# A change to a kernel

A Trainium2 kernel in raw Bass. Each change is traced through the code before it is run; then its result is given, and at the end why.

## The kernel

This version passes the check below. Parts that the changes do not touch are left out, as marked.

~~~python
import concourse.bass as bass
from concourse import mybir
from contextlib import ExitStack
def conv_attn_hybrid_kernel(nc, x, norm_w, norm_b, wq, bq, wk, bk, wv, bv_rows, wo, bo,
                            l1_wqT, l1_bq, l1_wkvT, l1_bkv_rows, router_w, router_b_rows,
                            expert_w, expert_b3, c_ident, c_center, c_mean, c_group, c_sel, c_lower,
                c_edges, out):
    fp32, bf16, fp16, i32 = mybir.dt.float32, mybir.dt.bfloat16, mybir.dt.float16, mybir.dt.int32
    ALU = mybir.AluOpType
    ACT = mybir.ActivationFunctionType
    AX = mybir.AxisListType
    B, C, N = x.shape
    P = 128
    T = 512
    NCH = N // T
    KT = N // P
    GROUP_CH = 4
    NP = KT // 2
    E = router_w.shape[1]
    GPARTS = 3
    NB = N // 256
    GN_EPS = LN_EPS = 1e-5
# ... lines 23 to 32 stand in the diff
        def sb(name, shape, dt=fp32):
            return ctx.enter_context(nc.sbuf_tensor(name, shape, dt))
        def pb(name, shape):
            return ctx.enter_context(nc.psum_tensor(name, shape, fp32))
        def sem(name):
            return ctx.enter_context(nc.semaphore(name))
        ident = sb("ident", [P, P])
        identb = sb("identb", [P, P], bf16)
        center = sb("center", [P, P])
        meancol = sb("meancol", [P, 1])
        group = sb("group", [P, P])
# ... lines 44 to 49 stand in the diff
        wkv1_s = sb("wkv1_s", [P, 2 * P])
        cols = sb("cols", [P, 6])
        gw_c, gb_c, bq_c, bk_c, bo_c, bq1_c = (cols[:, i:i + 1] for i in range(6))
        bv_s = sb("bv_s", [P, P])
        bkv1_s = sb("bkv1_s", [P, 2 * P])
        rw_s = sb("rw_s", [P, E])
        rb_s = sb("rb_s", [P, E])
        ew_s = sb("ew_s", [P, E, P])
        eb_s = sb("eb_s", [E * GPARTS, P])
# ... lines 59 to 61 left out
        vs = sb("vs", [P, KT, P])
        st = sb("st", [P, NP, 2 * T])
        self32 = st[0:E * GPARTS, NP - 1, 0:E * P]
        wabs = st[:, 0, 0:2 * P].rearrange("p (a n) -> p a n", a=2)
        bstats = sb("bstats", [P, NCH, 6])
        chst = sb("chst", [P, 2])
        gst = sb("gst", [P, 2])
# ... lines 69 to 88 left out
        rsm = [sb(f"rsm{k}", [P, 4, 4]) for k in range(2)]
# ... lines 90 to 98 left out
        lg, ex, em, gt, gr = (sb(n, [P, 4, E]) for n in ("lg", "ex", "em", "gt", "gr"))
        lm, es, er = (sb(n, [P, 4]) for n in ("lm", "es", "er"))
        above, equal = (sb(n, [P, 4, E * E]) for n in ("above", "equal"))
        rank = sb("rank", [P, 4, E])
        g24 = sb("g24", [P, 4, GPARTS * E], bf16)
        gT = sb("gT", [GPARTS * E, T], bf16)
        gTf = sb("gTf", [GPARTS * E, T])[:, :]
        zg = sb("zg", [P, 2, T])
        ob = sb("ob", [P, T])
        SB = 3
        psS = pb("psS", [P, SB, T])
# ... lines 110 to 112 left out
        ps1 = pb("ps1", [P, T])
        ps2 = pb("ps2", [P, T])
        consts_loaded, consts_made, x_loaded = sem("consts_loaded"), sem("consts_made"), sem("x_loaded")
# ... lines 116 to 118 left out
        prep_step, group_summed, h_ready = sem("prep_step"), sem("group_summed"), sem("h_ready")
        q_made, k_made, v_made = sem("q_made"), sem("k_made"), sem("v_made")
        high_parts, low_parts, v_stored = sem("high_parts"), sem("low_parts"), sem("v_stored")
        scores_ready, scores_copied, max_taken, shifted = (
            sem(n) for n in ("scores_ready", "scores_copied", "max_taken", "shifted"))
# ... lines 124 to 130 left out
        centered, center_copied, squared, var_ready, rsqrt_step, ln_diag, ln_spread, normed = (
            [sem(f"{n}{k}") for k in range(2)] for n in
            ("centered", "center_copied", "squared", "var_ready", "rsqrt_step", "ln_diag", "ln_spread", "normed"))
# ... lines 134 to 136 left out
        window_scaled, attended, t1_ready, logits_made, gate_step, exps_made = (
            sem(n) for n in ("window_scaled", "attended", "t1_ready", "logits_made", "gate_step", "exps_made"))
        gates_turned, gates_stored, gate_spread, gated, expert_done, result_ready, stored = (
            sem(n) for n in ("gates_turned", "gates_stored", "gate_spread", "gated", "expert_done",
                             "result_ready", "stored"))
        block = ctx.enter_context(nc.Block())
        n_const = [0]
        def walk(eng, prepare, first_scores, chunk, step):
            def image(b, n0, first=False, last=False):
                first_scores(b, n0)
                stage = (lambda what: None) if last else (lambda what: what)
                if first:
                    for c in range(NCH - 2):
                        chunk(b, c, c, c % 2, 2, stage("statistics") if c == 1 else None)
                else:
                    chunk(b, 0, n0, 0, 2, None)
                    chunk(b, 1, n0 + 1, 1, 2, stage("statistics"))
                    with eng.Fori(1, NCH // 2 - 1) as twos:
# ... lines 155 to 157 left out
                chunk(b, NCH - 2, n0 + NCH - 2, 0, 1, stage("normalise"))
                chunk(b, NCH - 1, n0 + NCH - 1, 1, 0, stage("project"))
            prepare()
            image(0, 0, first=True)
            with eng.Fori(1, B - 1) as b:
                image(b, b * NCH)
            image(B - 1, (B - 1) * NCH, last=True)
            for n in range(B * NCH, B * NCH + LAG):
                for j in range(-1, NP + 1):
                    step(n, n % NCH, n % 2, j)
        def has(n, lag):
            return not isinstance(n, int) or lag <= n < B * NCH + lag
        def tile_in_image(c, back):
            return (c - back) % NCH if isinstance(c, int) else c - back
        @block.sync
        def _(sp):
            def const(dst, src):
                sp.dma_start(dst, src).then_inc(consts_loaded, 16)
                n_const[0] += 16
            for i, v in enumerate((norm_w, norm_b, bq, bk, bo, l1_bq)):
                const(cols[:, i:i + 1], v)
            for dst, src in ((group, c_group), (wq_s, wq), (wk_s, wk), (wv_s, wv), (bv_s, bv_rows)):
# ... lines 180 to 192 left out
            def store(m, b, j):
                sp.wait_ge(result_ready, m + 1)
# ... lines 195 to 206 left out
            def image(b, n0, first=False, last=False):
                for c in range(NCH):
                    load_residual(n0 + c, b, c)
                    if not first or c >= LAG:
                        store(n0 + c - LAG, b if c >= LAG else b - 1, (c - LAG) % NCH)
                if not last:
                    next_x(b + 2)
            image(0, 0, first=True)
            with sp.Fori(1, B - 2) as b:
                image(b, b * NCH)
            for b in range(B - 2, B):
                image(b, b * NCH, last=True)
            for m in range(B * NCH - LAG, B * NCH):
# ... lines 220 to 229 stand in the diff
                nc.gpsimd.tensor_tensor(dgn[:, :, :], ident[:, :].unsqueeze(1).to_broadcast([P, 4, P]),
                                        rsm[k][:, 3, :].unsqueeze(2).to_broadcast([P, 4, P]),
                                        ALU.mult).then_inc(ln_diag[k], 1)
            def add_rows(n, j):
                pool.wait_ge(probs_ready, NP * n + j + 1)
                if j == 1:
                    if not (isinstance(n, int) and n == 0):
                        pool.wait_ge(sums_ready, n)
                    a = st[:, 0, :]
                else:
                    pool.wait_ge(rows_added, NP * n + j - 1)
                    a = rs[:, :]
                nc.gpsimd.tensor_tensor(rs[:, :], a, st[:, j, :], ALU.add).then_inc(rows_added, 1)
            def fold_rows(n):
                pool.wait_ge(rows_added, NP * n + NP - 1)
                nc.gpsimd.tensor_tensor(rs[:, 0:T], rs[:, 0:T], rs[:, T:2 * T], ALU.add).then_inc(rows_added, 1)
            def mask_edges(m):
                pool.wait_ge(l1_kv_stored, 2 * m + 2)
                for s in (0, 1):
                    last = nc.gpsimd.tensor_tensor(v3[:, :, 2 * s, :], v3[:, :, 1, :],
                                                   edges[:, s, :].unsqueeze(2).to_broadcast([P, 4, P]), ALU.mult)
# ... lines 251 to 261 stand in the diff
                        add_rows(n, j)
                    side(n, c, par, j)
# ... lines 264 to 269 stand in the diff
            act.wait_ge(consts_loaded, CONSTS)
            nc.scalar.activation(sel[:, :, :].rearrange("p a n -> p (a n)"), self32, ACT.Copy).then_inc(consts_made, 1)
            nc.scalar.activation(identb[:, :], ident[:, :], ACT.Copy).then_inc(consts_made, 1)
            nc.scalar.activation(wabs[:, 0, :], wq_s[:, :], ACT.Abs).then_inc(abs_made, 1)
            nc.scalar.activation(wabs[:, 1, :], wk_s[:, :], ACT.Abs).then_inc(abs_made, 1)
            nc.scalar.activation(cabs[:, :], cols[:, 0:4], ACT.Abs).then_inc(abs_made, 1)
            act.wait_ge(setup_step, SETUP_STEPS)
            def normalise(b, t):
                if t == 0:
                    act.wait_ge(prep_step, PREP_STEPS * b + PREP_STEPS)
# ... lines 280 to 285 left out
            def prepare():
                for t in range(NCH):
                    normalise(0, t)
                    if t:
                        high_part(0, t - 1, kh, k_made, 0, bk_c)
                        high_part(0, t - 1, qh, q_made, 1, bq_c)
# ... lines 292 to 298 stand in the diff
                nc.scalar.activation(st[:, k // 2, (k % 2) * T:(k % 2 + 1) * T], psS[:, k % SB, :],
                                     ACT.Copy).then_inc(scores_copied, 1)
            def exponentiate(n, j):
                act.wait_ge(shifted, NP * n + j + 1)
                nc.scalar.activation(st[:, j, :], st[:, j, :], ACT.Exp, scale=sc[:, :]).then_inc(probs_ready, 1)
            def first_scores(b, n0):
                for k in range(KT):
# ... lines 306 to 319 left out
            def exp_logits(m):
                act.wait_ge(gate_step, GATE_STEPS * m + 3)
                nc.scalar.activation(ex[:, :, :], em[:, :, :], ACT.Exp).then_inc(exps_made, 1)
            def store_gates(m):
                act.wait_ge(gates_turned, m + 1)
                nc.scalar.activation(gT[:, :], ps2[0:GPARTS * E, 0:T // 2].bitcast(bf16), ACT.Copy).then_inc(gates_stored, 1)
                act.wait_ge(gates_stored, 2 * m + 1)
                nc.scalar.activation(gTf, gT[:, :], ACT.Copy).then_inc(gates_stored, 1)
            def copy_heads(n):
                act.wait_ge(pv_done, NP * n + NP)
                nc.scalar.activation(osb[:, :], psO[:, :], ACT.Copy).then_inc(heads_copied, 1)
            def side(n, c, par, j):
                if has(n, 1):
                    if j == 2:
                        ln_center(0, n - 1)
                    if j == 6:
                        l1_query(n - 1, 1 - par)
                if has(n, 2):
                    if j == 12:
                        scale_window(n - 2, tile_in_image(c, 2), min(n, B * NCH) if isinstance(n, int) else n)
# ... lines 340 to 348 stand in the diff
                    exponentiate(n, j)
                for j in range(NP):
                    if ahead:
                        copy_scores(n + 1, 2 * j)
                        copy_scores(n + 1, 2 * j + 1)
                    side(n, c, par, j)
                    if j + 3 < NP:
                        exponentiate(n, j + 3)
                    if stage == "normalise" and 4 <= j < 4 + NCH:
                        normalise(b + 1, j - 4)
                    if stage == "project" and j % 2 == 0:
                        high_part(b + 1, j // 2, kh, k_made, 0, bk_c)
                        high_part(b + 1, j // 2, qh, q_made, 1, bq_c)
                copy_heads(n)
            walk(act, prepare, first_scores, chunk, side)
        @block.vector
# ... lines 365 to 386 stand in the diff
                    nonlocal k
                    ins.then_inc(setup_step, 1)
                    k += 1
                    dve.wait_ge(setup_step, k)
                dve.wait_ge(abs_made, 3)
                link(v.scalar_tensor_tensor(most[:, :], cabs[:, 0:1], XHAT_MAX, cabs[:, 1:2], ALU.mult, ALU.add))
                dve.wait_ge(bounds_made, 1)
                link(v.tensor_tensor(bound[:, :], ps0[:, 0:2], cabs[:, 2:4], ALU.add))
                dve.wait_ge(bounds_turned, 1)
                link(v.tensor_reduce(amr[:, :], ps0[0:2, 0:P], AX.X, ALU.max))
                link(v.tensor_scalar(amd[:, :], ident[0:2, 0:2], amr[:, :], None, ALU.mult))
                dve.wait_ge(bounds_shared, 1)
                link(v.tensor_scalar(ag[:, :], ps0[:, 0:2], 1e-15, 1.0 / TOP, ALU.max, ALU.mult))
                link(v.reciprocal(ipw[:, :], ag[:, :]))
                link(v.tensor_scalar(pw[:, :].bitcast(i32), ipw[:, :].bitcast(i32), 0x7F800000, None, ALU.bitwise_and))
                link(v.reciprocal(ipw[:, :], pw[:, :]))
                link(v.tensor_scalar(sc[:, :], ipw[:, 0:1], ipw[:, 1:2], float(C) ** -0.5, ALU.mult, ALU.mult))
                link(v.tensor_scalar(wq_s[:, :], wq_s[:, :], pw[:, 0:1], None, ALU.mult))
                link(v.tensor_scalar(wk_s[:, :], wk_s[:, :], pw[:, 1:2], None, ALU.mult))
                link(v.tensor_scalar(bq_c, bq_c, pw[:, 0:1], None, ALU.mult))
                link(v.tensor_scalar(bk_c, bk_c, pw[:, 1:2], None, ALU.mult))
                assert k == SETUP_STEPS, k
# ... lines 409 to 411 left out
            def prep_chain(b, k0):
                def link(ins):
                    ins.then_inc(prep_step, 1)
                    link.k += 1
                    dve.wait_ge(prep_step, PREP_STEPS * b + link.k)
                link.k = k0
                return link
            def tile_statistics(b, t):
                if t == 0:
                    dve.wait_ge(x_loaded, 16 * NCH * (b + 1))
                v.bn_stats(bstats[:, t, :], h[:, t * T:(t + 1) * T]).then_inc(prep_step, 1)
            def channel_statistics(b):
                dve.wait_ge(prep_step, PREP_STEPS * b + NCH)
                v.memset(gsm[:, 7:8], 0.0)
                link = prep_chain(b, NCH)
                link(v.bn_aggr(chst[:, :], bstats[:, :, :].rearrange("p a n -> p (a n)")))
                v.scalar_tensor_tensor(chst[:, 1:2], chst[:, 0:1], chst[:, 0:1], chst[:, 1:2], ALU.mult,
# ... lines 429 to 442 stand in the diff
                v.tensor_scalar(s[6], s[4], -1.0, None, ALU.mult).then_inc(prep_step, 1)
                assert link.k + 1 == PREP_STEPS, link.k
            def low_part(b, t, i, dst, high, bank, bias):
                tile = slice(t * T, (t + 1) * T)
                dve.wait_ge(high_parts, 2 * (NCH * b + t) + i + 1)
                v.scalar_tensor_tensor(dst[:, tile], psS[:, bank, :], bias, high[:, tile], ALU.add,
                                       ALU.subtract).then_inc(low_parts, 1)
            def store_values(b, t):
                dve.wait_ge(v_made, NCH * b + t + 1)
                v.tensor_tensor(vs[:, 4 * t:4 * t + 4, :], psS[:, 2, :].rearrange("p (a n) -> p a n", a=4),
                                bv_s[:, :].unsqueeze(1).to_broadcast([P, 4, P]), ALU.add).then_inc(v_stored, 1)
# ... lines 454 to 456 left out
            def prepare():
                clear_window()
                for t in range(NCH):
                    tile_statistics(0, t)
                channel_statistics(0)
                copy_group_statistics(0)
                group_norm(0)
                for t in range(NCH):
# ... lines 465 to 471 stand in the diff
                    dve.wait_ge(max_taken, KT * n + k)
                    v.tensor_tensor(acc[:, :], psS[:, k % SB, :], acc[:, :], ALU.max).then_inc(max_taken, 1)
            def diagonal(dst, col):
                return v.tensor_tensor(dst[:, :, :], ident[:, :].unsqueeze(1).to_broadcast([P, 4, P]),
                                       col.unsqueeze(2).to_broadcast([P, 4, P]), ALU.mult)
            def query_maxima(n):
                dve.wait_ge(max_turned, n + 1)
                v.tensor_reduce(mq[:, :].unsqueeze(2), ps1[:, :].rearrange("p (a n) -> p a n", a=4), AX.X,
# ... lines 480 to 484 left out
            def invert_sums(n):
                dve.wait_ge(sums_ready, n + 1)
                v.reciprocal(rl[:, :], ps2[:, 0:4]).then_inc(sums_inverted, 1)
# ... lines 488 to 491 left out
            def norm_heads(n):
                dve.wait_ge(sums_spread, n + 1)
                dve.wait_ge(heads_copied, n + 1)
                v.tensor_tensor(osb[:, :], ps2[:, :], osb[:, :], ALU.mult).then_inc(heads_normed, 1)
            def residual(n, par):
                dve.wait_ge(heads_mixed, n + 1)
                dve.wait_ge(residual_loaded, 16 * (n + 1))
                v.scalar_tensor_tensor(tt[:, par, :], ps1[:, :], bo_c, xr[:, :], ALU.add,
                                       ALU.add).then_inc(layer0_out, 1)
# ... lines 501 to 506 stand in the diff
            def first_scores(b, n0):
# ... lines 508 to 520 stand in the diff
            def l1_keys_values(m, i):
                dve.wait_ge(l1_kv_made, 2 * m + i + 1)
                kv = ps0[:, :].rearrange("p (a n) -> p a n", a=2)
                v.tensor_tensor(k3[:, 2 * i:2 * i + 2, :], kv[:, :, 0:P],
                                bkv1_s[:, 0:P].unsqueeze(1).to_broadcast([P, 2, P]), ALU.add)
                v.tensor_tensor(v3[:, 2 * i:2 * i + 2, 1, :], kv[:, :, P:2 * P],
                                bkv1_s[:, P:2 * P].unsqueeze(1).to_broadcast([P, 2, P]), ALU.add).then_inc(l1_kv_stored, 1)
            def add_windows(m, j, i):
# ... lines 529 to 533 left out
                v.tensor_tensor(have, ps0[:, 0:2 * P], have, ALU.add).then_inc(window_added, 1)
                v.tensor_copy(mst[:, bass.ds(slot + 2 * P, P)], ps0[:, 2 * P:3 * P]).then_inc(window_added, 1)
            def l1_residual(m, par):
                dve.wait_ge(attended, m + 1)
                if not (isinstance(m, int) and m == 0):
                    dve.wait_ge(result_ready, m)
                v.tensor_tensor(t1[:, :], ps0[:, :], tt[:, par, :], ALU.add).then_inc(t1_ready, 1)
            def gate_chain(m, k0):
                def link(ins):
                    ins.then_inc(gate_step, 1)
                    link.k += 1
                    dve.wait_ge(gate_step, GATE_STEPS * m + link.k)
                link.k = k0
                return link
            def gate_logits(m):
                dve.wait_ge(logits_made, m + 1)
                link = gate_chain(m, 0)
# ... lines 551 to 558 stand in the diff
                last = v.tensor_tensor(equal[:, :, :].rearrange("p a (e n) -> p a e n", e=E), other, own, ALU.is_equal)
                link(last)
# ... lines 561 to 570 stand in the diff
                link(v.reciprocal(er[:, :], es[:, :]))
                link(v.tensor_tensor(gt[:, :, :], gt[:, :, :], er[:, :].unsqueeze(2).to_broadcast([P, 4, E]), ALU.mult))
                link(v.tensor_copy(g24[:, :, 0:E], gt[:, :, :]))
                link(v.tensor_tensor(gr[:, :, :], gt[:, :, :], g24[:, :, 0:E], ALU.subtract))
                link(v.tensor_copy(g24[:, :, E:2 * E], gr[:, :, :]))
                v.tensor_tensor(g24[:, :, 2 * E:3 * E], gr[:, :, :], g24[:, :, E:2 * E],
                                ALU.subtract).then_inc(gate_step, 1)
                assert link.k + 1 == GATE_STEPS, link.k
            def gate_input(m, e):
                dve.wait_ge(gate_spread, E * m + e + 1)
                if e >= 2:
                    dve.wait_ge(expert_done, E * m + e - 1)
                v.tensor_tensor(zg[:, e % 2, :], ps2[:, :], z[:, :], ALU.mult).then_inc(gated, 1)
            def result(m):
                dve.wait_ge(expert_done, E * m + E)
                if not (isinstance(m, int) and m == 0):
                    dve.wait_ge(stored, 16 * m)
                v.tensor_tensor(ob[:, :], ps1[:, :], t1[:, :], ALU.add).then_inc(result_ready, 1)
            def side(n, c, par, j):
                if has(n, 1):
                    if j == -1:
                        invert_sums(n - 1)
                    if j == 0:
                        norm_heads(n - 1)
# ... lines 595 to 601 stand in the diff
                        l1_keys_values(n - 1, j - 7)
# ... lines 603 to 623 stand in the diff
                side(n, c, par, -1)
                shift(n, 2)
                side(n, c, par, 0)
                shift(n, 3)
                for j in range(NP):
                    if ahead:
                        take_max(n + 1, 2 * j)
                        take_max(n + 1, 2 * j + 1)
                    if 0 < j < NP - 1:
                        side(n, c, par, j)
                    if j + 4 < NP:
                        shift(n, j + 4)
                    if stage == "statistics":
                        if j < NCH:
# ... lines 638 to 644 stand in the diff
                    if stage == "project":
                        if j == 0:
                            clear_window()
                        if j % 2 == 0:
                            low_parts_of(b + 1, j // 2)
                        else:
                            store_values(b + 1, j // 2)
                if ahead:
                    query_maxima(n + 1)
                side(n, c, par, NP - 1)
            walk(dve, prepare, first_scores, chunk, side)
        @block.tensor
# ... lines 657 to 663 stand in the diff
                last = mm(ps0[:, i:i + 1], wabs[:, i, :], most[:, :], start=True, stop=True)
            last.then_inc(bounds_made, 1)
            pe.wait_ge(setup_step, 2)
            mm(ps0[0:2, 0:P], bound[:, :], ident[:, :], start=True, stop=True).then_inc(bounds_turned, 1)
# ... lines 668 to 678 stand in the diff
                pe.wait_ge(h_ready, i + 1)
                if t:
                    pe.wait_ge(low_parts, 2 * i - 1)
                mm(psS[:, 0, :], wk_s[:, :], h[:, tile], start=True, stop=True).then_inc(k_made, 1)
                if t:
                    pe.wait_ge(low_parts, 2 * i)
                mm(psS[:, 1, :], wq_s[:, :], h[:, tile], start=True, stop=True).then_inc(q_made, 1)
            def project_values(b, t):
                if t:
                    pe.wait_ge(v_stored, NCH * b + t)
                for u in range(4):
                    last = mm(psS[:, 2, u * P:(u + 1) * P], h[:, t * T + u * P:t * T + (u + 1) * P],
# ... lines 691 to 705 stand in the diff
                mm(dst, kh[:, key], qh[:, qs], start=True, stop=False)
                mm(dst, kh[:, key], ql[:, qs], start=False, stop=False)
                mm(dst, kl[:, key], qh[:, qs], start=False, stop=True).then_inc(scores_ready, 1)
            def values(n, j):
                pe.wait_ge(probs_ready, NP * n + j + 1)
                if j == 0 and not (isinstance(n, int) and n == 0):
                    pe.wait_ge(heads_copied, n)
                for u in range(2):
                    last = mm(psO[:, :], vs[:, 2 * j + u, :], st[:, j, u * T:(u + 1) * T],
                              start=(j == 0 and u == 0), stop=(j == NP - 1 and u == 1))
                last.then_inc(pv_done, 1)
            def turn_max(n):
                pe.wait_ge(max_taken, KT * n + KT)
                for u in range(4):
                    last = nc.tensor.transpose(ps1[:, u * P:(u + 1) * P], acc[:, u * P:(u + 1) * P], ident[:, :])
                last.then_inc(max_turned, 1)
            def spread_max(n):
                pe.wait_ge(max_diag, n + 1)
                mm(psM[:, :], ones[:, :], dgm[:, :, :].rearrange("p a n -> p (a n)"), start=True,
                   stop=True).then_inc(max_spread, 1)
            def sum_rows(n):
                pe.wait_ge(rows_added, NP * n + NP)
                for u in range(4):
                    last = mm(ps2[:, u:u + 1], rs[:, u * P:(u + 1) * P], ones[:, 0:1], start=True, stop=True)
                last.then_inc(sums_ready, 1)
            def spread_sums(n):
                pe.wait_ge(sums_diag, n + 1)
                mm(ps2[:, :], ones[:, :], dgl[:, :, :].rearrange("p a n -> p (a n)"), start=True,
                   stop=True).then_inc(sums_spread, 1)
            def mix_heads(n):
                pe.wait_ge(heads_normed, n + 1)
                mm(ps1[:, :], wo_s[:, :], osb[:, :], start=True, stop=True).then_inc(heads_mixed, 1)
            def first_scores(b, n0):
                pe.wait_ge(low_parts, 2 * NCH * b + 2 * NCH)
                pe.wait_ge(v_stored, NCH * b + NCH)
                for k in range(KT):
                    scores(n0, 0, k, True)
                turn_max(n0)
                for k in range(SB):
                    scores(n0 + 1, 1, k)
                spread_max(n0)
            def ln_center(k, m, src, ready):
# ... lines 748 to 750 left out
                mm(ps0[:, :], center[:, :], src, start=True, stop=True).then_inc(centered[k], 1)
            def ln_variance(k, m):
                pe.wait_ge(squared[k], m + 1)
                for u in range(4):
                    last = mm(ps0[:, u:u + 1], sq[:, u * P:(u + 1) * P], meancol[:, :], start=True, stop=True)
                last.then_inc(var_ready[k], 1)
            def ln_spread_rsqrt(k, m):
                pe.wait_ge(ln_diag[k], m + 1)
                mm(ps0[:, :], ones[:, :], dgn[:, :, :].rearrange("p a n -> p (a n)"), start=True,
                   stop=True).then_inc(ln_spread[k], 1)
            def l1_queries(m):
                pe.wait_ge(normed[0], m + 1)
                mm(ps0[:, :], wq1_s[:, :], y[:, :], start=True, stop=True).then_inc(l1_q_made, 1)
            def l1_keys_values(m, i):
# ... lines 765 to 767 left out
                for u in range(2):
                    last = mm(ps0[:, 2 * u * P:2 * (u + 1) * P], y[:, (2 * i + u) * P:(2 * i + u + 1) * P],
                              wkv1_s[:, :], start=True, stop=True)
                last.then_inc(l1_kv_made, 1)
            def l1_block(m, i):
# ... lines 773 to 775 left out
                for u in range(2):
                    last = mm(ps0[:, 0:3 * P], k3[:, 2 * i + u, :],
                              v3[:, 2 * i + u, :, :].rearrange("p a n -> p (a n)"), start=(u == 0), stop=(u == 1))
                last.then_inc(block_summed, 1)
            def l1_attend(m, par):
                pe.wait_ge(window_scaled, m + 1)
                pe.wait_ge(l1_q_stored, m + 1)
                for i in range(2):
                    last = mm(ps0[:, 2 * i * P:2 * (i + 1) * P], mcur[:, i, :], q1[:, par, 2 * i * P:2 * (i + 1) * P],
                              start=True, stop=True)
                last.then_inc(attended, 1)
            def router(m):
                pe.wait_ge(normed[1], m + 1)
                pe.wait_ge(heads_normed, min(m + LAG, B * NCH) if isinstance(m, int) else m + LAG)
                for u in range(4):
                    last = mm(ps2[:, u * E:(u + 1) * E], z[:, u * P:(u + 1) * P], rw_s[:, :], start=True, stop=True)
                last.then_inc(logits_made, 1)
            def turn_gates(m):
                pe.wait_ge(gate_step, GATE_STEPS * m + GATE_STEPS)
                dst = ps2[0:GPARTS * E, 0:T // 2].bitcast(bf16)
                for u in range(4):
                    last = nc.tensor.transpose(dst[:, u * P:(u + 1) * P], g24[:, u, :], identb[:, :])
                last.then_inc(gates_turned, 1)
            def expert_bias(m):
                pe.wait_ge(gates_stored, 2 * m + 2)
                mm(ps1[:, :], eb_s[:, :], gTf, start=True, stop=False)
            def spread_gate(m, e):
                if e:
                    pe.wait_ge(gated, E * m + e)
                mm(ps2[:, :], sel[:, e, :], gT[:, :], start=True, stop=True).then_inc(gate_spread, 1)
            def expert(m, e):
                pe.wait_ge(gated, E * m + e + 1)
                mm(ps1[:, :], ew_s[:, e, :], zg[:, e % 2, :], start=False, stop=(e == E - 1)).then_inc(expert_done, 1)
            def heads(n, j):
                if has(n, 1):
                    if j == 0:
                        spread_sums(n - 1)
                    if j == 1:
# ... lines 814 to 832 stand in the diff
                        ln_center(0, n - 1, tt[:, 1 - par, :], layer0_out)
                    if j == 3:
                        ln_variance(0, n - 1)
                    if j == 5:
                        ln_spread_rsqrt(0, n - 1)
                    if j == 6:
# ... lines 839 to 843 left out
                if has(n, 2):
                    if j == 13:
                        l1_attend(n - 2, par)
                    if j == 14:
                        ln_center(1, n - 2, t1[:, :], t1_ready)
                    if j == 15:
                        ln_variance(1, n - 2)
# ... lines 851 to 866 stand in the diff
                        else:
                            project_values(b + 1, j // 2)
                if ahead:
                    turn_max(n + 1)
                if ahead == 2:
                    for k in range(SB):
# ... lines 873 to 878 stand in the diff
                side(n, c, par, j)
            walk(pe, prepare, first_scores, chunk, drain)
def kernel(**inputs):
    import numpy as np
    import concourse.bacc as bacc
    from concourse.bass_utils import run_bass_kernel_spmd
# ... lines 885 to 894 left out
    group = np.zeros((c, c), f)
    for g in range(0, c, 4):
        group[g:g + 4, g:g + 4] = 0.25
# ... lines 898 to 909 left out
    arrays = {
# ... lines 911 to 923 left out
        "c_mean": np.full((128, 1), 1.0 / c, f), "c_group": group,
# ... lines 925 to 932 left out
~~~

## The check

Each version is built for the chip and then run in the instruction-level simulator with its race detector on. The run must end, and the outputs must be finite and agree with the reference within bounds. A version can fail by a data race, a semaphore race, a deadlock, NaN or inf, wrong values, a read of memory that it has not written, or a refusal by the build. The simulator fills memory that was never written with NaN and refuses most reads of bytes that still belong to an earlier tile.

## Change 1, to the kernel above

~~~diff
--- before.py
+++ after.py
@@ -23,10 +23,10 @@
     XHAT_MAX = float(GROUP_CH * N) ** 0.5
     TOP = 32768.0
     RSQRT_SEED = float(0x5F3759DF)
-    RSQRT_STEPS = 12
+    RSQRT_STEPS = 16
     LAG = 3
     SETUP_STEPS = 13
-    PREP_STEPS = NCH + 19
+    PREP_STEPS = NCH + 23
     GATE_STEPS = 15
     ctx = ExitStack()
     with ctx:
@@ -44,6 +44,7 @@
         ones = sb("ones", [P, P])
         sel = sb("sel", [E * GPARTS, E, P], bf16)
         lower = sb("lower", [P, E * E])
+        halves = sb("halves", [P, 4])
         edges = sb("edges", [P, 2, 4])
         wq_s, wk_s, wv_s, wo_s = (sb(n, [P, P]) for n in ("wq_s", "wk_s", "wv_s", "wo_s"))
         wq1_s = sb("wq1_s", [P, P])
@@ -220,10 +221,31 @@
                 store(m, m // NCH, m % NCH)
             sp.wait_ge(stored, 16 * B * NCH)
         CONSTS = n_const[0]
+        def rsqrt_seed(eng, s, step, base, k):
+            eng.tensor_scalar(s[1].bitcast(i32), s[0].bitcast(i32), 1, None, ALU.logical_shift_right).then_inc(step, 1)
+            eng.wait_ge(step, base + k + 1)
+            eng.tensor_scalar(s[3].bitcast(i32), s[1].bitcast(i32), -1.0, RSQRT_SEED, ALU.mult, ALU.add).then_inc(step, 1)
+            eng.tensor_scalar(s[0], s[0], -0.5, None, ALU.mult).then_inc(step, 1)
+            return k + 3
+        def rsqrt_newton(eng, s, step, base, k, halves):
+            for _ in range(3):
+                eng.wait_ge(step, base + k)
+                eng.tensor_tensor(s[1], s[3], s[3], ALU.mult).then_inc(step, 1)
+                eng.wait_ge(step, base + k + 1)
+                eng.tensor_tensor(s[2], s[1], s[0], ALU.mult).then_inc(step, 1)
+                eng.wait_ge(step, base + k + 2)
+                eng.tensor_tensor(s[1], s[2], halves, ALU.add).then_inc(step, 1)
+                eng.wait_ge(step, base + k + 3)
+                eng.tensor_tensor(s[3], s[3], s[1], ALU.mult).then_inc(step, 1)
+                k += 4
+            return k
         @block.gpsimd
         def _(pool):
             nc.gpsimd.memset(ones[:, :], 1.0).then_inc(consts_made, 1)
-            def ln_diagonal(k, m):
+            nc.gpsimd.memset(halves[:, :], 1.5).then_inc(consts_made, 1)
+            def ln_rsqrt(k, m):
+                s = [rsm[k][:, i, :] for i in range(4)]
+                assert rsqrt_newton(nc.gpsimd, s, rsqrt_step[k], RSQRT_STEPS * m, 4, halves[:, :]) == RSQRT_STEPS
                 pool.wait_ge(rsqrt_step[k], RSQRT_STEPS * m + RSQRT_STEPS)
                 if not (isinstance(m, int) and m == 0):
                     pool.wait_ge(ln_spread[k], m)
@@ -251,11 +273,11 @@
                 last.then_inc(edges_masked, 1)
             def side(n, c, par, j):
                 if j == 4 and has(n, 1):
-                    ln_diagonal(0, n - 1)
+                    ln_rsqrt(0, n - 1)
                 if j == 9 and has(n, 1):
                     mask_edges(n - 1)
                 if j == NP and has(n, 2):
-                    ln_diagonal(1, n - 2)
+                    ln_rsqrt(1, n - 2)
             def chunk(b, c, n, par, ahead, stage):
                 for j in range(NP):
                     if j:
@@ -264,6 +286,7 @@
                 fold_rows(n)
                 side(n, c, par, NP)
             pool.wait_ge(consts_loaded, CONSTS)
+            pool.wait_ge(consts_made, 4)
             walk(pool, lambda: None, lambda b, n0: None, chunk, side)
         @block.scalar
         def _(act):
@@ -292,7 +315,7 @@
                 high_part(0, NCH - 1, kh, k_made, 0, bk_c)
                 high_part(0, NCH - 1, qh, q_made, 1, bq_c)
             def copy_scores(n, k):
-                act.wait_ge(scores_ready, KT * n + k + 1)
+                act.wait_ge(max_taken, KT * n + k + 1)
                 if not (isinstance(n, int) and n == 0):
                     act.wait_ge(pv_done, NP * (n - 1) + k // 2 + 1)
                     act.wait_ge(rows_added, NP * (n - 1) + max(k // 2, 1))
@@ -340,9 +363,9 @@
                     if j == 14:
                         ln_center(1, n - 2)
                 if has(n, 3):
-                    if j == 1:
+                    if j == 2:
                         exp_logits(n - 3)
-                    if j == 4:
+                    if j == 5:
                         store_gates(n - 3)
             def chunk(b, c, n, par, ahead, stage):
                 for j in range(3):
@@ -365,22 +388,7 @@
         def _(dve):
             v = nc.vector
             dve.wait_ge(consts_loaded, CONSTS)
-            def rsqrt(s, step, base, k0):
-                def link(ins):
-                    ins.then_inc(step, 1)
-                    link.k += 1
-                    dve.wait_ge(step, base + link.k)
-                link.k = k0
-                link(v.tensor_scalar(s[1].bitcast(i32), s[0].bitcast(i32), 1, None, ALU.logical_shift_right))
-                link(v.tensor_scalar(s[3].bitcast(i32), s[1].bitcast(i32), -1.0, RSQRT_SEED, ALU.mult, ALU.add))
-                for i in range(3):
-                    link(v.tensor_tensor(s[1], s[3], s[3], ALU.mult))
-                    link(v.scalar_tensor_tensor(s[2], s[1], -0.5, s[0], ALU.mult, ALU.mult))
-                    last = v.scalar_tensor_tensor(s[3], s[2], 1.5, s[3], ALU.add, ALU.mult)
-                    if i < 2:
-                        link(last)
-                last.then_inc(step, 1)
-                return link.k + 1
+            dve.wait_ge(consts_made, 4)
             def setup():
                 k = 0
                 def link(ins):
@@ -429,14 +437,15 @@
                                        ALU.add).then_inc(prep_step, 1)
             def copy_group_statistics(b):
                 dve.wait_ge(group_summed, b + 1)
-                v.tensor_copy(gst[:, :], ps1[:, 0:2]).then_inc(prep_step, 1)
+                v.tensor_copy(gst[:, :], ps2[:, 0:2]).then_inc(prep_step, 1)
             def group_norm(b):
                 dve.wait_ge(prep_step, PREP_STEPS * b + NCH + 3)
                 link = prep_chain(b, NCH + 3)
                 s = [gsm[:, i:i + 1] for i in range(8)]
                 link(v.scalar_tensor_tensor(s[4], gst[:, 0:1], gst[:, 0:1], gst[:, 1:2], ALU.mult, ALU.subtract))
                 link(v.tensor_scalar(s[0], s[4], -1.0, GN_EPS, ALU.mult, ALU.add))
-                link.k = rsqrt(s, prep_step, PREP_STEPS * b, link.k)
+                link.k = rsqrt_seed(v, s, prep_step, PREP_STEPS * b, link.k)
+                link.k = rsqrt_newton(v, s, prep_step, PREP_STEPS * b, link.k, halves[:, 0:1])
                 dve.wait_ge(prep_step, PREP_STEPS * b + link.k)
                 link(v.tensor_tensor(s[5], s[3], gw_c, ALU.mult))
                 link(v.scalar_tensor_tensor(s[4], gst[:, 0:1], s[5], gb_c, ALU.mult, ALU.subtract))
@@ -465,7 +474,7 @@
                     low_parts_of(0, t)
                     store_values(0, t)
             def take_max(n, k):
-                dve.wait_ge(scores_copied, KT * n + k + 1)
+                dve.wait_ge(scores_ready, KT * n + k + 1)
                 if k == 0:
                     v.tensor_copy(acc[:, :], psS[:, k % SB, :]).then_inc(max_taken, 1)
                 else:
@@ -501,6 +510,7 @@
             def shift(n, j):
                 if j == 0:
                     dve.wait_ge(max_spread, n + 1)
+                dve.wait_ge(scores_copied, KT * n + 2 * j + 2)
                 pair = st[:, j, :].rearrange("p (a n) -> p a n", a=2)
                 v.tensor_tensor(pair, pair, psM[:, :].unsqueeze(1).to_broadcast([P, 2, T]),
                                 ALU.subtract).then_inc(shifted, 1)
@@ -508,13 +518,12 @@
                 for k in range(KT):
                     take_max(n0, k)
                 query_maxima(n0)
-            def ln_rsqrt(k, m):
+            def ln_variance(k, m):
                 dve.wait_ge(var_ready[k], m + 1)
                 s = [rsm[k][:, i, :] for i in range(4)]
-                base = RSQRT_STEPS * m
                 v.tensor_scalar(s[0], ps0[:, 0:4], LN_EPS, None, ALU.add).then_inc(rsqrt_step[k], 1)
-                dve.wait_ge(rsqrt_step[k], base + 1)
-                assert rsqrt(s, rsqrt_step[k], base, 1) == RSQRT_STEPS
+                dve.wait_ge(rsqrt_step[k], RSQRT_STEPS * m + 1)
+                rsqrt_seed(v, s, rsqrt_step[k], RSQRT_STEPS * m, 1)
             def ln_scale(k, m, dst):
                 dve.wait_ge(ln_spread[k], m + 1)
                 v.tensor_tensor(dst[:, :], ps0[:, :], xc[:, :], ALU.mult).then_inc(normed[k], 1)
@@ -551,8 +560,10 @@
                 link(v.tensor_tensor(lg[:, :, :], ps2[:, 0:4 * E].rearrange("p (a n) -> p a n", a=4),
                                      rb_s[:, :].unsqueeze(1).to_broadcast([P, 4, E]), ALU.add))
                 link(v.tensor_reduce(lm[:, :].unsqueeze(2), lg[:, :, :], AX.X, ALU.max))
-                link(v.tensor_tensor(em[:, :, :], lg[:, :, :], lm[:, :].unsqueeze(2).to_broadcast([P, 4, E]),
-                                     ALU.subtract))
+                v.tensor_tensor(em[:, :, :], lg[:, :, :], lm[:, :].unsqueeze(2).to_broadcast([P, 4, E]),
+                                ALU.subtract).then_inc(gate_step, 1)
+            def gate_ranks(m):
+                link = gate_chain(m, 3)
                 grid = [P, 4, E, E]
                 other, own = lg[:, :, :].unsqueeze(2).to_broadcast(grid), lg[:, :, :].unsqueeze(3).to_broadcast(grid)
                 v.tensor_tensor(above[:, :, :].rearrange("p a (e n) -> p a e n", e=E), other, own, ALU.is_gt)
@@ -561,10 +572,12 @@
                 link(v.tensor_tensor(equal[:, :, :], equal[:, :, :],
                                      lower[:, :].unsqueeze(1).to_broadcast([P, 4, E * E]), ALU.mult))
                 link(v.tensor_tensor(above[:, :, :], above[:, :, :], equal[:, :, :], ALU.add))
-                link(v.tensor_reduce(rank[:, :, :].rearrange("p a n -> p (a n)").unsqueeze(2),
-                                     above[:, :, :].rearrange("p a (e n) -> p (a e) n", e=E), AX.X, ALU.add))
+                v.tensor_reduce(rank[:, :, :].rearrange("p a n -> p (a n)").unsqueeze(2),
+                                above[:, :, :].rearrange("p a (e n) -> p (a e) n", e=E), AX.X,
+                                ALU.add).then_inc(gate_step, 1)
             def gate_weights(m):
                 dve.wait_ge(exps_made, m + 1)
+                dve.wait_ge(gate_step, GATE_STEPS * m + 7)
                 link = gate_chain(m, 7)
                 link(v.scalar_tensor_tensor(gt[:, :, :], rank[:, :, :], 1.5, ex[:, :, :], ALU.is_lt, ALU.mult))
                 link(v.tensor_reduce(es[:, :].unsqueeze(2), gt[:, :, :], AX.X, ALU.add))
@@ -595,7 +608,7 @@
                     if j == 1:
                         residual(n - 1, 1 - par)
                     if j == 3:
-                        ln_rsqrt(0, n - 1)
+                        ln_variance(0, n - 1)
                     if j == 5:
                         ln_scale(0, n - 1, y)
                     if j in (7, 8):
@@ -603,21 +616,23 @@
                     if j in (10, 11):
                         add_windows(n - 1, tile_in_image(c, 1), j - 10)
                 if has(n, 3):
-                    if j == 0:
+                    if j == 1:
                         ln_scale(1, n - 3, z)
-                    if j == 1:
+                    if j == 2:
                         gate_logits(n - 3)
-                    if j == 2:
+                    if j == 3:
+                        gate_ranks(n - 3)
+                    if j == 4:
                         gate_weights(n - 3)
-                    if 5 <= j < 5 + E:
-                        gate_input(n - 3, j - 5)
-                    if j == 13:
+                    if 6 <= j < 6 + E:
+                        gate_input(n - 3, j - 6)
+                    if j == 6 + E:
                         result(n - 3)
                 if has(n, 2):
                     if j == 13:
                         l1_residual(n - 2, par)
                     if j == 15:
-                        ln_rsqrt(1, n - 2)
+                        ln_variance(1, n - 2)
             def chunk(b, c, n, par, ahead, stage):
                 shift(n, 0)
                 shift(n, 1)
@@ -638,7 +653,7 @@
                             tile_statistics(b + 1, j)
                         if j == NCH:
                             channel_statistics(b + 1)
-                        if j == NP - 2:
+                        if j == NP - 1:
                             copy_group_statistics(b + 1)
                     if stage == "normalise" and j == 2:
                         group_norm(b + 1)
@@ -657,7 +672,7 @@
         def _(pe):
             mm = nc.tensor.matmul
             pe.wait_ge(consts_loaded, CONSTS)
-            pe.wait_ge(consts_made, 3)
+            pe.wait_ge(consts_made, 4)
             pe.wait_ge(abs_made, 3)
             pe.wait_ge(setup_step, 1)
             for i in range(2):
@@ -668,11 +683,9 @@
             pe.wait_ge(setup_step, 4)
             mm(ps0[:, 0:2], ones[0:2, :], amd[:, :], start=True, stop=True).then_inc(bounds_shared, 1)
             pe.wait_ge(setup_step, SETUP_STEPS)
-            def group_statistics(b, m):
+            def group_statistics(b):
                 pe.wait_ge(prep_step, PREP_STEPS * b + NCH + 2)
-                if m is not None:
-                    pe.wait_ge(result_ready, m + 1)
-                mm(ps1[:, 0:2], group[:, :], chst[:, :], start=True, stop=True).then_inc(group_summed, 1)
+                mm(ps2[:, 0:2], group[:, :], chst[:, :], start=True, stop=True).then_inc(group_summed, 1)
             def project_keys_queries(b, t):
                 i = NCH * b + t
                 tile = slice(t * T, (t + 1) * T)
@@ -691,15 +704,15 @@
                               wv_s[:, :], start=True, stop=True)
                 last.then_inc(v_made, 1)
             def prepare():
-                group_statistics(0, None)
+                group_statistics(0)
                 for t in range(NCH):
                     project_keys_queries(0, t)
                     project_values(0, t)
             def scores(n, c, k, after_image=False):
                 if k >= SB:
-                    pe.wait_ge(max_taken, KT * n + k - SB + 1)
+                    pe.wait_ge(scores_copied, KT * n + k - SB + 1)
                 elif not after_image:
-                    pe.wait_ge(max_taken, KT * (n - 1) + KT - (KT - 1 - k) % SB)
+                    pe.wait_ge(scores_copied, KT * (n - 1) + KT - (KT - 1 - k) % SB)
                 qs = bass.ds(c * T, T)
                 key = slice(k * P, (k + 1) * P)
                 dst = psS[:, k % SB, :]
@@ -814,19 +827,19 @@
                         mix_heads(n - 1)
             def side(n, c, par, j):
                 if has(n, 3):
-                    if j == 0:
+                    if j == 1:
                         ln_spread_rsqrt(1, n - 3)
-                    if j == 1:
+                    if j == 2:
                         router(n - 3)
-                    if j == 4:
+                    if j == 5:
                         turn_gates(n - 3)
-                    if j == 5:
+                    if j == 6:
                         expert_bias(n - 3)
                         spread_gate(n - 3, 0)
-                    if 5 < j < 5 + E:
-                        spread_gate(n - 3, j - 5)
-                        expert(n - 3, j - 6)
-                    if j == 5 + E:
+                    if 6 < j < 6 + E:
+                        spread_gate(n - 3, j - 6)
+                        expert(n - 3, j - 7)
+                    if j == 6 + E:
                         expert(n - 3, E - 1)
                 if has(n, 1):
                     if j == 2:
@@ -851,16 +864,19 @@
             def chunk(b, c, n, par, ahead, stage):
                 side(n, c, par, 0)
                 for j in range(NP):
-                    values(n, j)
+                    if j < NP - 1:
+                        values(n, j)
                     heads(n, j)
                     if ahead:
                         for k in (2 * j, 2 * j + 1):
                             if k >= SB:
                                 scores(n + 1, c + 1, k)
+                    if j == NP - 1:
+                        values(n, j)
                     if j:
                         side(n, c, par, j)
-                    if stage == "statistics" and j == NP - 2:
-                        group_statistics(b + 1, n - LAG if has(n, LAG) else None)
+                    if stage == "statistics" and j == NP - 1:
+                        group_statistics(b + 1)
                     if stage == "project":
                         if j % 2 == 0:
                             project_keys_queries(b + 1, j // 2)
@@ -873,6 +889,8 @@
                         scores(n + 2, c + 2, k)
                 if ahead:
                     spread_max(n + 1)
+                if stage == "statistics":
+                    pe.wait_ge(prep_step, PREP_STEPS * (b + 1) + NCH + 3)
                 sum_rows(n)
             def drain(n, c, par, j):
                 heads(n, j)
~~~

### Trace

1. The hunks in order.
 - Constants: RSQRT_STEPS 12→16, PREP_STEPS NCH+19→NCH+23.
 - New SBUF `halves` [P,4] fp32.
 - `rsqrt_seed`/`rsqrt_newton` become shared; Pool memsets `halves` (a fourth `consts_made`), and Pool runs the LayerNorm Newton steps on `rsm[k]`.
 - Pool and DVE wait `consts_made` 4; PE moves from 3 to 4.
 - ACT `copy_scores` waits `max_taken`; DVE `take_max` waits `scores_ready`; PE `scores` waits `scores_copied`; `shift` waits `scores_copied`.
 - Layer-1 work for n-3 moves one step later on ACT, DVE and PE; `gate_logits` is split.
 - Group statistics move from ps1 to ps2 at j = NP-1; PE waits `prep_step` before `sum_rows`.
 - PE issues `values(n, NP-1)` after the scores of that step.

2. Counts. `rsqrt_seed` increments three times: k+1 shift, then magic and half-scale. `rsqrt_newton` adds 3×4 = 12. LayerNorm: 1 for the epsilon add, 3 for the seed, 12 for Newton = 16, and the assert gets 4+12 = 16. Group norm formerly counted 2 + 3×3 = 11 in rsqrt; now 15, so PREP_STEPS rises by 4, to NCH+23. GATE_STEPS: three increments in `gate_logits`, four in `gate_ranks` (equal/above, mult, add, reduce), and `gate_chain(m, 7)` next; unchanged.

3. Are seed accesses ordered? After shift, `wait_ge(base+k+1)` covers s[1]. Magic reads s[1]; half-scale reads and writes s[0]; s[0] was last read by shift, which has completed. Newton waits base+k with k=4 (LayerNorm), which covers both. In Newton, s[1] = s[3]² after the wait; s[2] = s[1]·s[0]; s[1] = s[2]+1.5; s[3] *= s[1]. Each has a wait ahead. With s[0] = -0.5v the formula gives s3·(1.5 - 0.5·v·s3²), correct.

4. Does one semaphore incremented by DVE and then Pool race? Pool's first wait is 16m+4, which needs all four DVE increments; Pool then serialises 5..16. DVE's next increment on rsqrt_step[k] for m+1 must follow Pool's end. `ln_variance(k, m+1)` waits `var_ready`, which follows `ln_spread` and `normed` of m by PE order; `ln_diag` followed Pool's wait for 16m+16. Ordered transitively. DVE's write of s[0] for m+1 follows Pool's last reads by the same chain, including the `dgn` read of row 3.

5. Pool operands: `tensor_tensor` on SBUF with [P,4] fp32 only, no PSUM operand. `eng.tensor_tensor` on `nc.gpsimd` is already used. Partition ownership is per core, with semaphore waits between. `halves[:, 0:1]` matches s columns [P,1] in group norm. Legal.

6. Constants. Pool: two memsets; ACT: sel and identb; total 4, all from setup. A wait for 4 needs all. DVE now waits 4 before `setup()`. ACT's two come after `consts_loaded` only, and before its `setup_step` wait, so no cycle. One question is `sel`'s source `self32` lying in st; ACT reads it before any st user. Closed.

7. Scores pipeline. New order per bank: PE writes bank k%3 → DVE max → ACT copy → PE rewrite. `take_max` k waits `scores_ready` KT·n+k+1. `copy_scores` waits `max_taken` +1 of the same k, so the copy of k follows the max of k, never together on a bank. PE's rewrite waits `scores_copied` of k-3, which implies the max. For k<SB the previous chunk's counts are 32-(31-k)%3: k=0 → 31%3=1 → 31, meaning index 30, bank 0; k=1 → 32, index 31, bank 1; k=2 → 30, index 29, bank 2. Right.
 For first_scores of a later image, `after_image=True` skips this wait; `low_parts` and `v_stored` waits cover psS. `project_keys_queries(t=0)` writes banks 0 and 1 and waits only `h_ready` at t=0 in the printed lines. `h_ready` follows ACT's `normalise`. In the "project" stage chunk ahead is 0, so the last scores belong to that same chunk n (computed in the "normalise" chunk), and their last copies in ACT's queue lie in that earlier chunk, at j=15. High parts come later. PE at project chunk j=0 writes psS bank 0 after `values(n,0)`, which waits `probs_ready` NP·n+1, i.e. exp of pair 0, after shift(n,0), after `max_spread(n)`, after `max_turned`, after all `max_taken` of n. That covers DVE's reads, but ACT's copies of k=29..31 now come after the maxima, and must be ordered too.

8. Does anything order those copies before PE's write? `exponentiate(n,0)` is on ACT after `copy_scores(n,31)` in program order: chunk n-1 runs copies up to 31, then `copy_heads(n-1)`, then chunk n starts with `exponentiate(n, 0..2)`. ACT is strict FIFO; its queue completing exp 0 (`probs_ready`) follows the copies. The Trainium skill says queues are strict FIFO, and exp also starts after `shifted`. `shifted` NP·n+1 waits only `scores_copied` KT·n+2. PE also waits `h_ready` for the image, an ACT-made event issued in the normalise chunk, j=4..11, before copies 24..31. So the order rests on ACT's in-order completion through `probs_ready`. In addition PE itself, in the normalise stage, has ahead 1. In-order engine completion of a later ACT instruction is what the detector must accept. For the `side` on ACT, `l1_query` and others are also later. Old code had PE's bank freed by max_taken, which came after the copies by semaphore.9. Memory of other moved work. PE `router` (side 2) waits `normed[1]` ahead of `ln_center(0, n-1)` in the same side call, so `ln_scale`'s ps0 read at DVE j=1 is over before ps0 is rewritten. Group statistics on ps2 at j=15: `expert(E-1)` waits the last `gated`, so DVE has finished reading ps2. `sum_rows` is held behind `prep_step` NCH+3, after DVE's copy of ps2[:, 0:2]. Step 8's doubt closes likewise: the skill calls ScalarE strict FIFO, and `probs_ready` comes from a later instruction there.

10. Slot progress. At j=15 PE needs copies 27 and 28, pairs 13 and 14, whose `pv_done` came at j≤14; then `values(n,15)` frees copies 30 and 31. The statistics wait sits after `spread_max`, and DVE copies right after `group_summed`. No cycle there.

11. DVE side order for the delayed tail. `l1_residual(n-2)` stays at j == 13, with `dve.wait_ge(result_ready, m)`, m = n-2. `result(n-3)` raises that semaphore to n-2, and moves from `j == 13`, where the has(n, 3) block precedes has(n, 2), to `j == 6 + E`. Is the producer still ahead of the wait on the same queue? That holds for E ≤ 7 and fails for E = 8.

12. The value of E is `router_w.shape[1]`, not printed. The old schedule put `result` at literal 13 and PE's last expert at `5 + E`, which coincide at E = 8. `g24` has GPARTS·E columns, 24 at E = 8, and `self32` takes E·P columns of a 2T = 1024 row, exactly full at 8. These point to 8 but do not prove it.

13. With E = 8, take n = 3: DVE at j=13 runs `l1_residual(1)` and waits `result_ready` ≥ 1. `result(0)` is the only incrementer and is queued at j=14 behind that wait. DVE stops; PE then lacks `t1_ready` and `max_taken`, and ACT lacks `max_taken`. The first Fori image or the unrolled start reaches it on every schedule.

14. Everything else traced closes; the riskiest new sharing, psS, closes by `scores_copied` for the rewrites in `scores` and by `probs_ready` at the first projection. The forecast is a hang in DVE at j=13, resting on E = 8 as the printed names and the old literal suggest; a smaller E would leave no fault found.

Verdict before the run: it deadlocks (chance of passing: 36 in 100).

### Result

The version deadlocked.

~~~text
DeadlockException: Deadlock detected!
simulate(): machine quiescent with 53 timeline(s) still parked — deadlock:
  core 0 I-109: parked on SemWait { wait: SyncWait { sync_type: semaphore, id: 171, ant_name: Some("result_ready"), wait_mode: sem_ge_imm, wait_value: Some(1), wait_reg: None }, receive_overhead_ns: 0 }
  core 0 I-15269: parked on SemWait { wait: SyncWait { sync_type: semaphore, id: 162, ant_name: Some("t1_ready"), wait_mode: sem_ge_imm, wait_value: Some(2), wait_reg: None }, receive_overhead_ns: 29 }
  core 0 I-3714: parked on SemWait { wait: SyncWait { sync_type: semaphore, id: 120, ant_name: Some("max_taken"), wait_mode: sem_ge_imm, wait_value: Some(157), wait_reg: None }, receive_overhead_ns: 4 }
[cut]
~~~

## Trying a fix

Step 13 found it. `result_ready` 1 is what `l1_residual(1)` and `store(0, ...)` await; `t1_ready` 2 is PE's `ln_center(1, 1, ...)`; `max_taken` 157 = 4·32 + 28 + 1 is `copy_scores(4, 28)`. The message is cut. `l1_residual` must queue after `result`, hence step 14.

~~~diff
--- before.py
+++ after.py
@@ -630,5 +630,5 @@
                         result(n - 3)
                 if has(n, 2):
-                    if j == 13:
+                    if j == 14:
                         l1_residual(n - 2, par)
                     if j == 15:
~~~

At j = 14 the `has(n, 3)` block queues `result(n - 3)` first. PE issues scores 28 and 29, then `expert(n - 3, E - 1)`, before `ln_center(1, n - 2, ...)` waits for `t1_ready`, so neither engine needs the other's later step. ACT's `ln_center` at 14 likely waits on that PE work only. No count or space changes. The risk left is a race or a later stall, at the group statistics perhaps, that the early deadlock hid. Chance of passing: 84 in 100.

The patched version passed the check.

The run confirms the order `result` before `l1_residual`; the pass is the simulator's, not a chip's. The patch cures the fault and keeps the whole change; it gives up the step that `l1_residual` had ahead of TensorE's `ln_center` at `j == 14`. The literal 14 serves E up to 8 only. "`t1_ready` 2 is PE's `ln_center(1, 1, ...)`" is inferred from the call, which passes `t1_ready`: that function's waits are left out. ACT's `ln_center` is left out too, so what it waits for cannot be checked here.

## Why change 1 failed

Where one in-order queue alone raises a semaphore, a wait for it on that queue must stand behind the instruction that brings it to the awaited count. Before the change both calls ran at `j == 13`, and the `has(n, 3)` block, printed first, queued `result` ahead of `l1_residual`. At n = 2, m = 0 skips the wait. The rule comes from the code's queue order; the Trainium skill's PSUM page calls the VectorE queue strict FIFO, so a chip would hang too (not run).

The trace in hindsight. Steps 11 to 13 decided it, by the true cause. Step 1's "one step later" is loose, since `gate_weights` moves two, from `j == 2` to `j == 4`. Step 12 could only infer E, which is not printed. The result settles it: the hang needs 6 + E > 13, and `self32` spans `E * P` of a 1024-column row, so E is 8. Step 13's open choice of place is settled by the code: n = 3 lies in the unrolled first image. Its `max_taken` for PE is loose: PE stops at `t1_ready`, since `scores` now waits for `scores_copied` and PE's printed wait for `max_taken` is in `turn_max`, later in the chunk. No second fault was named, and none showed; the patched version keeps the psS, Newton and ps2 changes that steps 3 to 10 closed.

To carry over. When a software-pipelined schedule is shifted by a step, put numbers on each producer's slot and each consumer's slot on the same engine queue, and check that no wait precedes the only instruction that can bring its semaphore to the awaited count.
